# A change to a kernel

A Trainium2 kernel in Tile for eight cores. Each change is traced through the code before it is run; then its result is given, and at the end why.

## The inputs

From the reference program:

~~~python
kernel_name = 'mk_adj_ffn_d1_adj_r2_57984c'
~~~

The reference program's inputs, by name, type and shape, before any split over the cores:

~~~text
x: bfloat16 [4096, 128]
adj: bfloat16 [4096, 4096]
L0_gnn_kernel: bfloat16 [128, 128]
L0_gnn_bias: bfloat16 [128]
L0_gnn_beta: bfloat16 [4096]
L0_ffn_Wr: bfloat16 [128, 64]
L0_ffn_br: bfloat16 [64]
L0_ffn_W1: bfloat16 [64, 128, 256]
L0_ffn_b1: bfloat16 [64, 256]
L0_ffn_W2: bfloat16 [64, 256, 128]
L0_ffn_b2: bfloat16 [64, 128]
~~~

## The kernel

This version passes the check below.

~~~python
from concourse import mybir, bass
from concourse.libnrt import PhysicalAddress, get_dma_mask_from_physical, logical_to_physical_core_id
from concourse.masks import make_identity, make_upper_triangular
A = mybir.AluOpType
F = mybir.ActivationFunctionType
bf = mybir.dt.bfloat16
i32 = mybir.dt.int32
f32 = mybir.dt.float32
u32 = mybir.dt.uint32
C = 16
YW = 130
def input_shard_spec():
    rows = ("core_a", "core_b", "hbm")
    return {"x": (rows, None), "adj": (rows, None), "L0_gnn_beta": (rows,)}
def kernel(tc, ins, outs):
    nc = tc.nc
    out = outs[0]
    groups = [list(range(8))]
    with (
        tc.sbuf_pool(name="const", bufs=1) as cst,
        tc.sbuf_pool(name="work", bufs=1) as sb,
        tc.psum_pool(name="ps", bufs=1) as ps,
    ):
        gk = cst.tile([128, 128], bf, name="gk")
        x_lin = sb.tile([128, 4, 128], bf, name="x_lin")
        x_own = sb.tile([128, 4, 128], bf, name="x_own")
        adj = [sb.tile([128, 4096], bf, name=f"adj{t}") for t in range(2)]
        av = ins["adj"][0:256, :].rearrange("(p t) j -> p t j", t=2)
        def load_adj(q, t, h):
            q.dma_start(out=adj[t][:, h * 2048:(h + 1) * 2048], in_=av[:, t, h * 2048:(h + 1) * 2048])
        nc.scalar.dma_start(out=gk[:], in_=ins["L0_gnn_kernel"][:, :])
        nc.sync.dma_start(out=x_lin[:], in_=ins["x"].rearrange("(b p) f -> p b f", p=128))
        nc.scalar.preload_act_table_set("natural_log_exp_and_others")
        load_adj(nc.sync, 0, 0)
        nc.sync.dma_start(out=x_own[:].rearrange("p (h t) f -> p h t f", t=2), in_=ins["x"].rearrange("(h p t) f -> p h t f", h=2, t=2))
        beta_bf = cst.tile([128, 4], bf, name="beta_bf")
        nc.sync.dma_start(out=beta_bf[:].rearrange("p (h t) -> p h t", t=2), in_=ins["L0_gnn_beta"].rearrange("(h p t) -> p h t", h=2, t=2))
        wr_bf = cst.tile([128, 64], bf, name="wr_bf")
        nc.sync.dma_start(out=wr_bf[:], in_=ins["L0_ffn_Wr"][:, :])
        load_adj(nc.sync, 0, 1)
        nc.sync.dma_start(out=adj[1][:, 0:512], in_=av[:, 1, 0:512])
        gb = cst.tile([128, 128], bf, name="gb")
        def small_loads():
            nc.vector.memset(gb[0:1, 0:1], 0.0)
            nc.sync.dma_start(out=gb[:], in_=ins["L0_gnn_bias"][:].unsqueeze(0).to_broadcast([128, 128]))
            nc.sync.dma_start(out=br_bf[:], in_=ins["L0_ffn_br"][:].unsqueeze(0).to_broadcast([128, 64]))
            nc.sync.dma_start(out=b1r[:], in_=ins["L0_ffn_b1"][own8, :])
            nc.sync.dma_start(out=b2r[:], in_=ins["L0_ffn_b2"][own8, :])
        br_bf = cst.tile([128, 64], bf, name="br_bf")
        b1r = cst.tile([8, 256], bf, name="b1r")
        b2r = cst.tile([8, 128], bf, name="b2r")
        w1 = cst.tile([128, 8, 256], bf, name="w1")
        w2 = cst.tile([128, 8, 2, 128], bf, name="w2")
        sp_pid = nc.sync.partition_id()
        own8 = bass.ds(sp_pid * 8, 8)
        def load_w1():
            nc.sync.dma_start(out=w1[:], in_=ins["L0_ffn_W1"][own8, :, :].rearrange("e d h -> d e h"))
        def load_w2():
            nc.gpsimd.memset(w2[0:1, 0, 0, 0:1], 0.0)
            nc.sync.dma_start(out=w2[:], in_=ins["L0_ffn_W2"][own8, :, :].rearrange("e (p k) f -> p e k f", k=2))
        tailb = ps.tile([128, 4, 128], f32, name="tailb")
        turn = [0]
        own_tail = []
        def tail(w=128, b=0):
            if b == 2:
                if not own_tail:
                    own_tail.append(ps.tile([128, 4, 128], f32, name="pt", bufs=3))
                t = own_tail[0]
            else:
                t = tailb
            turn[0] += 1
            return t[:, turn[0] % 4, 0:w]
        def bank():
            return ps.tile([128, 512], f32, name="acc", bufs=2)
        warm = cst.tile([128, 128], bf, name="warm")
        idb = cst.tile([128, 128], bf, name="idb")
        eps = cst.tile([128, 1], f32, name="eps")
        cen = cst.tile([128, 128], bf, name="cen")
        idf = cst.tile([128, 128], f32, name="idf")
        tri = cst.tile([128, 128], bf, name="tri")
        iota_e = cst.tile([128, 64], f32, name="iota_e")
        iota_e1 = cst.tile([1, 64], f32, name="iota_e1")
        iota_c = cst.tile([128, 8, C, 8], bf, name="iota_c")
        ysend = sb.tile([128, 4, YW], bf, name="ysend")
        yself = sb.tile([128, 4, YW], bf, name="yself")
        def spin(n):
            idle = bank()
            for i in range(n):
                nc.tensor.matmul(idle[:, 0:128], lhsT=warm[:], rhs=warm[:], start=True, stop=True)
        def constants():
            nc.vector.memset(warm[:], 0.0)
            make_identity(nc, idb[:])
            nc.vector.memset(eps[:], 1e-5)
            nc.vector.memset(one[:], 1.0)
            nc.vector.memset(ysend[:, :, 128:YW], 1.0)
            for h in range(2):
                nc.gpsimd.memset(ev[h][:], 0.0)
            nc.vector.memset(yself[:, :, 128:YW], 1.0)
            spin(16)
            nc.vector.tensor_scalar(cen[:], idb[:], -1.0 / 128, None, op0=A.add)
        def more_constants():
            nc.gpsimd.tensor_copy(idf[:], idb[:])
            make_upper_triangular(nc, tri[:])
            nc.gpsimd.iota(iota_c[:], [[0, 8], [1, C], [0, 8]], base=1, channel_multiplier=0, allow_small_or_imprecise_dtypes=True)
            nc.gpsimd.iota(iota_e1[:], [[1, 64]], base=1, channel_multiplier=0, allow_small_or_imprecise_dtypes=True)
            nc.gpsimd.iota(iota_e[:], [[1, 64]], base=0, channel_multiplier=0, allow_small_or_imprecise_dtypes=True)
        def rstd_of(out_ap, var_ap):
            nc.scalar.activation(out_ap, var_ap, F.Ln, bias=eps[:, 0:1])
            nc.scalar.activation(out_ap, out_ap, F.Exp, scale=-0.5)
        yall = sb.tile([128, 8, 4 * YW], bf, name="yall")
        mk = lambda n: [sb.tile([128, 8, 2, C, 8], bf, name=f"{n}{h}") for h in range(2)]
        rx, sx, ry, sy = mk("rx"), mk("sx"), mk("ry"), mk("sy")
        ob = [sb.tile([128, 2, 128], bf, name=f"ob{h}") for h in range(2)]
        ev = [sb.tile([128, 8, 256], bf, name=f"ev{h}") for h in range(2)]
        flat = lambda t: t[:].rearrange("p r t c e -> p r (t c e)")
        xb = sb.tile([128, 4, 128], f32, name="xb")
        mv = sb.tile([128, 12, 2], f32, name="mv")
        rs = sb.tile([128, 12], f32, name="rs")
        kh = cst.tile([128, 128], bf, name="kh")
        kl = cst.tile([128, 128], bf, name="kl")
        wrc = cst.tile([128, 64], f32, name="wrc")
        xT = sb.tile([128, 512], bf, name="xT")
        def times_k(dst, cols, scale):
            pks = [ps.tile([128, 2, 128], f32, name="mm", bufs=2) for _ in range(2)]
            for b in range(4):
                pk = pks[b // 2][:, b % 2, :]
                nc.tensor.matmul(pk, lhsT=cols(b), rhs=kh[:], start=True, stop=False)
                nc.tensor.matmul(pk, lhsT=cols(b), rhs=kl[:], start=False, stop=True)
            for b in range(4):
                pk = pks[b // 2][:, b % 2, :]
                if b >= 2:
                    nc.scalar.activation(dst[:, b, 0:128], pk, F.Copy, scale=scale[:, b:b + 1])
                else:
                    nc.vector.tensor_scalar(dst[:, b, 0:128], pk, scale[:, b:b + 1], None, op0=A.mult)
        def four_stats(src, k):
            st = sb.tile([128, 4, 6], f32, name="st4", bufs=2)
            for b in range(4):
                nc.vector.bn_stats(st[:, b, :], src[:, b, :])
            for b in range(4):
                nc.vector.bn_aggr(mv[:, k + b, :], st[:, b, :])
        def own():
            pxT = ps.tile([128, 4, 128], bf, name="pt", bufs=3)
            pkc = tail()
            for b in range(4):
                nc.tensor.transpose(pxT[:, b, :], x_lin[:, b, :], idb[:])
            nc.tensor.matmul(pkc, lhsT=cen[:], rhs=gk[:], start=True, stop=True)
            nc.scalar.copy(xT[:], pxT[:].rearrange("p b q -> p (b q)"))
            st = sb.tile([128, 4, 6], f32, name="st4", bufs=2)
            for b in range(3):
                nc.vector.bn_stats(st[:, b, :], x_lin[:, b, :])
            nc.vector.tensor_copy(kh[:], pkc)
            nc.vector.bn_stats(st[:, 3, :], x_lin[:, 3, :])
            nc.vector.tensor_tensor(kl[:], pkc, kh[:], op=A.subtract)
            for b in range(4):
                nc.vector.bn_aggr(mv[:, b, :], st[:, b, :])
            rstd_of(rs[:, 0:4], mv[:, 0:4, 1])
            times_k(ysend, lambda b: xT[:, b * 128:(b + 1) * 128], rs[:, 0:4])
        def own_self():
            four_stats(x_own, 8)
            rstd_of(rs[:, 8:12], mv[:, 8:12, 1])
            times_k(yself, lambda b: xT[:].rearrange("f (h p t) -> f h t p", h=2, t=2)[:, b // 2, b % 2, :], rs[:, 8:12])
        beta = cst.tile([128, 4], f32, name="beta")
        br = cst.tile([128, 64], f32, name="br")
        dbeta = cst.tile([128, 4, 128], bf, name="dbeta")
        def own_rest():
            pw = tail(64)
            nc.tensor.matmul(pw, lhsT=cen[:], rhs=wr_bf[:], start=True, stop=True)
            nc.vector.tensor_copy(beta[:], beta_bf[:])
            for b in range(4):
                nc.vector.tensor_scalar(dbeta[:, b, :], idb[:], beta[:, b:b + 1], None, op0=A.mult)
            nc.vector.tensor_copy(wrc[:], pw)
            for b in range(4):
                nc.vector.tensor_tensor(xb[:, b, :], x_own[:, b, :], gb[:], op=A.add)
            nc.vector.tensor_copy(br[:], br_bf[:])
        aT = [sb.tile([128, 32, 128], bf, name=f"aT{t}") for t in range(2)]
        aT1 = sb.tile([128, 32, 256], bf, name="aTh")
        def T(b, g, dve):
            pt = ps.tile([128, 8, 128], bf, name="pt", bufs=3)
            for k in range(8):
                n = g * 8 + k
                nc.tensor.transpose(pt[:, k, :], adj[b][:, n * 128:(n + 1) * 128], idb[:])
            if dve:
                nc.vector.tensor_copy(aT[b][:, g * 8:(g + 1) * 8, :], pt[:])
            else:
                nc.scalar.copy(aT[b][:, g * 8:(g + 1) * 8, :], pt[:])
        def transposed_load(g):
            nc.sync.dma_start_transpose(aT1[:, g * 8:(g + 1) * 8, :], ins["adj"][256:512, g * 1024:(g + 1) * 1024])
        x1 = sb.tile([128, 4, 128], f32, name="x1")
        zb = sb.tile([128, 4, 128], bf, name="zb")
        sc = sb.tile([128, 4], f32, name="sc")
        S = [sb.tile([128, 8, C, 8], bf, name=f"S{b}") for b in range(4)]
        SG = [sb.tile([128, 8, C, 8], bf, name=f"SG{b}") for b in range(4)]
        m8 = sb.tile([128, 4, 8], f32, name="m8")
        lg = sb.tile([128, 4, 64], f32, name="lg")
        oh = sb.tile([128, 4, 2, 64], bf, name="oh")
        gt = sb.tile([128, 4, 64], bf, name="gt")
        gt2 = sb.tile([128, 4, 2, 64], bf, name="gt2")
        g = sb.tile([128, 3, 4], f32, name="g")
        gg = sb.tile([128, 4, 2], f32, name="gg")
        i8 = sb.tile([128, 4, 8], u32, name="i8")
        idx = sb.tile([128, 4, 2], f32, name="idx")
        one = cst.tile([128, 1], f32, name="one")
        sel = sb.tile([128, 4, 64], bf, name="sel")
        posm = sb.tile([128, 4, 64], bf, name="posm")
        accs = {}
        def Q(b, q):
            if q == 0:
                accs[b] = bank()
            pa = accs[b][:, 0:129]
            for n in range(q * 8, q * 8 + 8):
                r, c = divmod(n, 4)
                w = aT[b][:, n, :] if b < 2 else aT1[:, n, :].rearrange("p (q t) -> p t q", t=2)[:, b - 2, :]
                nc.tensor.matmul(pa, lhsT=w, rhs=yall[:, r, c * YW:c * YW + 129], start=(n == 0), stop=False)
            if q == 3:
                nc.tensor.matmul(pa, lhsT=dbeta[:, b, :], rhs=yself[:, b, 0:129], start=False, stop=True)
        def s0a(b):
            pa = accs.pop(b)
            nc.vector.reciprocal(sc[:, b:b + 1], pa[:, 128:129])
            nc.vector.scalar_tensor_tensor(x1[:, b, :], pa[:, 0:128], sc[:, b:b + 1], xb[:, b, :], op0=A.mult, op1=A.add)
        sts = {}
        def s0b(b):
            sts[b] = sb.tile([128, 6], f32, name="st", bufs=4)
            nc.vector.bn_stats(sts[b][:], x1[:, b, :])
        def s0c(b):
            nc.vector.bn_aggr(mv[:, 4 + b, :], sts.pop(b)[:])
        def s0(b):
            s0a(b), s0b(b), s0c(b)
        def over_slots(ap):
            return ap.rearrange("p (r e) -> p r e", r=8).unsqueeze(2).to_broadcast([128, 8, C, 8])
        pls = {}
        def s1a(b):
            pz = tail(128, b)
            nc.tensor.transpose(pz, x1[:, b, :], idf[:])
            pls[b] = sb.tile([128, 128], f32, name="xT1", bufs=2)
            nc.scalar.copy(pls[b][:], pz)
        def s1b(b):
            k = 4 + b
            rstd_of(rs[:, k:k + 1], mv[:, k, 1:2])
        def zs(b):
            k = 4 + b
            nc.gpsimd.tensor_scalar(zb[:, b, :], x1[:, b, :], mv[:, k, 0:1], rs[:, k:k + 1], op0=A.subtract, op1=A.mult)
        def s1(b):
            s1a(b), s1b(b), zs(b)
        def s2a(b):
            pl = tail(64, b)
            nc.tensor.matmul(pl, lhsT=pls.pop(b)[:], rhs=wrc[:], start=True, stop=True)
            pls[b] = pl
        def s2b(b):
            k = 4 + b
            nc.vector.scalar_tensor_tensor(lg[:, b, :], pls.pop(b), rs[:, k:k + 1], br[:], op0=A.mult, op1=A.add)
        def s2c(b):
            nc.vector.max(m8[:, b, :], lg[:, b, :])
        def s2d(b):
            nc.vector.tensor_scalar(sel[:, b, :], lg[:, b, :], m8[:, b, 1:2], None, op0=A.is_ge)
        def s2(b):
            s2a(b), s2b(b), s2c(b), s2d(b)
        def s3a(b):
            pr = tail(64, b)
            nc.tensor.matmul(pr, lhsT=tri[:], rhs=sel[:, b, :], start=True, stop=True)
            pls[b] = pr
        def s3b(b):
            nc.vector.tensor_tensor(posm[:, b, :], pls.pop(b), sel[:, b, :], op=A.mult)
        def s3c(b, rr=slice(0, 8)):
            nc.vector.tensor_tensor(S[b][:, rr], iota_c[:, rr], over_slots(posm[:, b, :])[:, rr], op=A.is_equal)
        def s3(b):
            s3a(b), s3b(b), s3c(b)
        def s4(b, on_dve=(False, False)):
            h, t = divmod(b, 2)
            for g in range(2):
                pd = bank() if b == 3 else ps.tile([128, 512], f32, name="mm", bufs=2)
                nc.tensor.matmul(pd[:], lhsT=zb[:, b, :],
                                 rhs=S[b][:, g * 4:(g + 1) * 4].rearrange("p r c e -> p (r c e)"), start=True, stop=True)
                d = sx[h][:, g * 4:(g + 1) * 4, t].rearrange("p r c e -> p r (c e)")
                if on_dve[g]:
                    nc.vector.tensor_copy(d, pd[:].rearrange("p (r f) -> p r f", r=4))
                else:
                    nc.scalar.copy(d, pd[:].rearrange("p (r f) -> p r f", r=4))
        G = [sb.tile([128, 8, 128], bf, name=f"G{b}") for b in range(4)]
        def pick(h):
            bs = slice(2 * h, 2 * h + 2)
            for b in (2 * h, 2 * h + 1):
                nc.vector.max_index(i8[:, b, :], m8[:, b, :], lg[:, b, :])
            nc.vector.tensor_copy(idx[:, bs], i8[:, bs, 0:2])
            nc.vector.tensor_tensor(
                oh[:, bs].rearrange("p t k e -> p (t k) e"),
                iota_e[:].unsqueeze(1).to_broadcast([128, 4, 64]),
                idx[:, bs].rearrange("p t k -> p (t k)").unsqueeze(2).to_broadcast([128, 4, 64]),
                op=A.is_equal,
            )
            nc.vector.tensor_tensor(g[:, 0, bs], m8[:, bs, 1], m8[:, bs, 0], op=A.subtract)
        def gates(h):
            bs = slice(2 * h, 2 * h + 2)
            nc.scalar.activation(g[:, 1, bs], g[:, 0, bs], F.Exp)
            nc.scalar.activation(g[:, 2, bs], g[:, 1, bs], F.Ln, bias=one[:, 0:1])
            nc.scalar.activation(gg[:, bs, 0], g[:, 2, bs], F.Exp, scale=-1.0)
            nc.gpsimd.tensor_tensor(gg[:, bs, 1], g[:, 1, bs], gg[:, bs, 0], op=A.mult)
            nc.gpsimd.tensor_tensor(
                gt2[:, bs].rearrange("p t k e -> p (t k) e"),
                oh[:, bs].rearrange("p t k e -> p (t k) e"),
                gg[:, bs].rearrange("p t k -> p (t k)").unsqueeze(2).to_broadcast([128, 4, 64]),
                op=A.mult,
            )
            nc.gpsimd.tensor_tensor(gt[:, bs], gt2[:, bs, 0, :], gt2[:, bs, 1, :], op=A.add)
        def gated(b, eng, rr=slice(0, 8)):
            eng.tensor_tensor(SG[b][:, rr], S[b][:, rr], over_slots(gt[:, b, :])[:, rr], op=A.mult)
        def prep_gate(b, eng):
            pg = ps.tile([128, 8, 128], bf, name="tailb") if b in (1, 3) else ps.tile([128, 8, 128], bf, name="pt", bufs=3)
            for r in range(8):
                nc.tensor.transpose(pg[:, r, :], SG[b][:, r].rearrange("p c e -> p (c e)"), idb[:])
            if eng is nc.scalar:
                eng.copy(G[b][:], pg[:])
            else:
                eng.tensor_copy(G[b][:], pg[:])
        bT = cst.tile([128, 3, 8], f32, name="bT")
        def biases():
            pb = ps.tile([128, 3, 8], bf, name="pt", bufs=3)
            for k in range(2):
                nc.tensor.transpose(pb[:, k, :], b1r[:].rearrange("e (h k) -> e k h", k=2)[:, k, :], idb[0:8, 0:8])
            nc.tensor.transpose(pb[:, 2, :], b2r[:], idb[0:8, 0:8])
            nc.vector.tensor_copy(bT[:], pb[:])
        hTs = {}
        def EA(h, e, act):
            mvg = rx[h][:, :, :, :, e].rearrange("p r t c -> p (r t c)")
            ph = ps.tile([128, 2, 256], f32, name="pt", bufs=3)
            hT = sb.tile([128, 2, 256], bf, name="hT", bufs=6)
            w1e = w1[:, e, :].rearrange("p (m k) -> p k m", k=2)
            for k in range(2):
                nc.tensor.matmul(ph[:, k, :], lhsT=w1e[:, k, :], rhs=mvg, start=True, stop=True)
            for k, act in enumerate(act if isinstance(act, tuple) else (act, act)):
                if act:
                    nc.scalar.activation(hT[:, k, :], ph[:, k, :], F.Relu, bias=bT[:, k, e:e + 1])
                else:
                    nc.vector.tensor_scalar(hT[:, k, :], ph[:, k, :], bT[:, k, e:e + 1], 0.0, op0=A.add, op1=A.max)
            hTs[h, e] = hT
        def EB(h, e, act):
            hT = hTs.pop((h, e))
            py = (bank() if e % 2 else ps.tile([128, 512], f32, name="mm", bufs=2))[:, 0:256]
            for k in range(2):
                nc.tensor.matmul(py, lhsT=w2[:, e, k, :], rhs=hT[:, k, :], start=(k == 0), stop=(k == 1))
            d = sy[h][:, :, :, :, e].rearrange("p r t c -> p (r t c)")
            if not act:
                nc.vector.tensor_scalar(d, py, bT[:, 2, e:e + 1], None, op0=A.add)
            else:
                nc.scalar.activation(d, py, F.Identity, bias=bT[:, 2, e:e + 1])
        ybs = {}
        def CT(b, split=True):
            h, t = divmod(b, 2)
            yb = sb.tile([128, 8, 128], bf, name="yb", bufs=2)
            parts = []
            for name, bufs, rr in (("pt", 3, range(0, 5)), ("mm", 2, range(5, 8))) if split else (("pt", 3, range(0, 8)),):
                py = ps.tile([128, len(rr), 128], bf, name=name, bufs=bufs)
                for j, r in enumerate(rr):
                    nc.tensor.transpose(py[:, j, :], ry[h][:, r, t].rearrange("p c e -> p (c e)"), idb[:])
                parts.append(py)
            ybs[b] = yb, parts
        def CE(b):
            yb, parts = ybs[b]
            if len(parts) == 1:
                nc.vector.tensor_copy(yb[:], parts[0][:])
            else:
                nc.vector.tensor_copy(yb[:, 0:5, :], parts[0][:])
                nc.scalar.copy(yb[:, 5:8, :], parts[1][:])
            ybs[b] = yb
        def CM(b):
            h, t = divmod(b, 2)
            po = bank()[:, 0:128]
            yb = ybs.pop(b)
            for i, r in enumerate(range(8)):
                nc.tensor.matmul(po, lhsT=G[b][:, r, :], rhs=yb[:, r, :], start=(i == 0), stop=(i == 7))
            nc.vector.tensor_tensor(ob[h][:, t, :], po, x1[:, b, :], op=A.add)
        cmax = sb.tile([1, 64], f32, name="cmax")
        ov = sb.tile([1, 64], f32, name="ov")
        past = sb.tile([128, 256], bf, name="past")
        excess = sb.tile([128, 1], f32, name="excess")
        flag = sb.tile([1, 1], i32, name="flag")
        cnt = sb.tile([1, 1], f32, name="cnt")
        nov = sb.tile([1, 1], i32, name="nov")
        def counts():
            pc = ps.tile([128, 512], f32, name="tailb")[0:1, 0:256]
            nc.tensor.matmul(pc, lhsT=tri[:, 127:128], rhs=sel[:].rearrange("p b e -> p (b e)"), start=True, stop=True)
            return pc
        def find_overflow():
            nc.gpsimd.tensor_scalar(past[:], posm[:].rearrange("p b e -> p (b e)"), -float(C), 0.0, op0=A.add, op1=A.max)
        def sum_overflow(last):
            pf = ps.tile([128, 512], f32, name="tailb")
            if last:
                nc.tensor.matmul(pf[0:1, 0:1], lhsT=excess[:], rhs=one[:], start=True, stop=True)
                nc.vector.tensor_scalar(flag[:], pf[0:1, 0:1], 1.0, None, op0=A.min)
            else:
                for k in range(2):
                    nc.tensor.matmul(pf[:, 0:1], lhsT=past[:, k * 128:(k + 1) * 128], rhs=tri[:, 127:128], start=(k == 0), stop=(k == 1))
                nc.vector.tensor_copy(excess[:], pf[:, 0:1])
        def overflow(some):
            with tc.If(some > 0):
                nc.vector.tensor_reduce(cmax[:], counts().rearrange("p (b e) -> p e b", b=4), axis=mybir.AxisListType.X, op=A.max)
                nc.vector.scalar_tensor_tensor(ov[:], cmax[:], C + 0.5, iota_e1[:], op0=A.is_gt, op1=A.mult)
                nc.vector.tensor_scalar(cmax[:], cmax[:], C + 0.5, None, op0=A.is_gt)
                nc.vector.tensor_reduce(cnt[:], cmax[:], axis=mybir.AxisListType.X, op=A.add)
                nc.vector.tensor_copy(nov[:], cnt[:])
                n = nc.values_load(nov[:], min_val=0, max_val=64)
                gov = sb.tile([128, 4, 64], f32, name="gov")
                zT = sb.tile([128, 512], bf, name="zT")
                pz = ps.tile([128, 4, 128], bf, name="pt", bufs=3)
                for b in range(4):
                    nc.tensor.transpose(pz[:, b, :], zb[:, b, :], idb[:])
                nc.vector.tensor_copy(zT[:], pz[:].rearrange("p b q -> p (b q)"))
                nc.vector.scalar_tensor_tensor(gov[:], posm[:], C + 0.5, gt[:], op0=A.is_gt, op1=A.mult)
                with tc.For_i(0, n, 1):
                    top = sb.tile([1, 8], f32, name="top")
                    topb = sb.tile([1, 1], bf, name="topb")
                    at = sb.tile([1, 1], i32, name="at")
                    nc.vector.max(top[:], ov[:])
                    nc.vector.tensor_copy(topb[:], top[:, 0:1])
                    nc.vector.tensor_scalar(at[:], top[:, 0:1], -1.0, None, op0=A.add)
                    nc.vector.scalar_tensor_tensor(ov[:], ov[:], top[:, 0:1], ov[:], op0=A.is_lt, op1=A.mult)
                    e = nc.values_load(at[:], engines=[mybir.EngineType.SP], min_val=0, max_val=63)
                    u1 = sb.tile([128, 256], bf, name="u1")
                    u2 = sb.tile([128, 2, 128], bf, name="u2")
                    c1b = sb.tile([128, 2], bf, name="c1b")
                    c1 = sb.tile([128, 2], f32, name="c1")
                    c2 = sb.tile([128, 128], bf, name="c2")
                    nc.sync.dma_start(out=u1[:], in_=ins["L0_ffn_W1"][bass.ds(e, 1), :, :].rearrange("o d h -> d (o h)"))
                    nc.sync.dma_start(out=u2[:], in_=ins["L0_ffn_W2"][bass.ds(e, 1), :, :].rearrange("o (p k) f -> p (o k) f", k=2))
                    nc.sync.dma_start(out=c1b[:], in_=ins["L0_ffn_b1"][bass.ds(e, 1), :].rearrange("o (p k) -> p (o k)", k=2))
                    nc.sync.dma_start(out=c2[:], in_=ins["L0_ffn_b2"][bass.ds(e, 1), :].to_broadcast([128, 128]))
                    pe = ps.tile([128, 512], f32, name="tailb")[:, 0:1]
                    col = sb.tile([128, 1], f32, name="col")
                    nc.tensor.matmul(pe, lhsT=tri[0:1, :], rhs=topb[:], start=True, stop=True)
                    nc.vector.tensor_scalar(col[:], pe, -1.0, None, op0=A.add)
                    one_e = sb.tile([128, 64], f32, name="one_e")
                    mine = sb.tile([128, 4, 64], f32, name="mine")
                    wt = sb.tile([128, 4], f32, name="wt")
                    nc.vector.tensor_scalar(one_e[:], iota_e[:], col[:, 0:1], None, op0=A.is_equal)
                    nc.vector.tensor_tensor(mine[:], gov[:], one_e[:].unsqueeze(1).to_broadcast([128, 4, 64]), op=A.mult)
                    nc.vector.tensor_reduce(wt[:], mine[:], axis=mybir.AxisListType.X, op=A.add)
                    nc.vector.tensor_copy(c1[:], c1b[:])
                    hO = sb.tile([128, 2, 512], bf, name="hO")
                    u1k = u1[:].rearrange("p (m k) -> p k m", k=2)
                    for k in range(2):
                        ph = bank()
                        nc.tensor.matmul(ph[:], lhsT=u1k[:, k, :], rhs=zT[:], start=True, stop=True)
                        nc.scalar.activation(hO[:, k, :], ph[:], F.Relu, bias=c1[:, k:k + 1])
                    py = ps.tile([128, 4, 128], f32, name="pt", bufs=3)
                    for b in range(4):
                        for k in range(2):
                            nc.tensor.matmul(py[:, b, :], lhsT=hO[:, k, b * 128:(b + 1) * 128], rhs=u2[:, k, :], start=(k == 0), stop=(k == 1))
                    yO = sb.tile([128, 4, 128], f32, name="yO")
                    nc.vector.tensor_tensor(yO[:], py[:], c2[:].unsqueeze(1).to_broadcast([128, 4, 128]), op=A.add)
                    for b in range(4):
                        nc.vector.scalar_tensor_tensor(x1[:, b, :], yO[:, b, :], wt[:, b:b + 1], x1[:, b, :], op0=A.mult, op1=A.add)
        E = mybir.EngineType
        D, ACT = False, True
        def gather(cc, dst, src, s):
            inc = cc.remote_dma_broadcast_einops(dst, src, remote_sem=cc.sems[s], repeat="R p f -> S p R f")
            cc.wait_inc(cc.sems[s], inc, acquire=[dst])
        def to_first(cc, dst, src, s):
            for arm in tc.SwitchCoreId([E.Pool], n=128):
                rank = arm.logical % 8
                chip = arm.logical - rank
                phys = [logical_to_physical_core_id(chip + r, arm.node_id_4) for r in range(8)]
                masks = [get_dma_mask_from_physical(p, phys[0]) for p in phys]
                pa = PhysicalAddress.from_phys(phys[0], node_id=arm.node_id_4)
                cc.remote_dma(dst[:, rank, :], src, remote_sem=cc.sems[s], pid=pa.pnc, routing_id=pa.rid, dma_engine_mask=masks[rank])
                if rank == 0:
                    cc.wait_inc(cc.sems[s], sum(m.bit_count() for m in masks), acquire=[dst])
        def a2a(cc, dst, src, s):
            inc = cc.remote_dma_broadcast_einops(flat(dst), flat(src), remote_sem=cc.sems[s], rearrange="R p S f -> S p R f")
            cc.wait_inc(cc.sems[s], inc, acquire=[flat(dst)])
        with tc.manual_schedule(engines={E.PE, E.DVE, E.Activation, E.Pool, E.SP}):
            with tc.collective(replica_groups=groups, shared_outs=[yall[:]], sems=1) as ca:
                constants()
                own()
                small_loads()
                gather(ca, yall[:], ysend[:].rearrange("p b f -> p (b f)"), 0)
            T(0, 0, True)
            own_self()
            T(0, 1, False)
            nc.scalar.dma_start(out=adj[1][:, 512:2048], in_=av[:, 1, 512:2048])
            T(0, 2, True), T(0, 3, False)
            more_constants()
            own_rest()
            nc.sync.dma_start_transpose(aT[1][:, 16:32, :], av[:, 1, 2048:4096])
            for g4 in range(4):
                transposed_load(g4)
            load_w1()
            spin(10)
            for q in range(4):
                Q(0, q)
            s0(0)
            T(1, 0, True)
            s1(0)
            T(1, 1, False)
            Q(1, 0)
            s2(0)
            Q(1, 1)
            s3(0)
            Q(1, 2), Q(1, 3)
            s0(1)
            Q(2, 0)
            s1(1)
            Q(3, 0)
            s2(1)
            s4(0, (False, False))
            s3(1)
            biases()
            Q(2, 1), Q(3, 1)
            pick(0)
            s4(1, (False, True))
            Q(2, 2)
            with tc.collective(
                replica_groups=groups,
                shared_outs=[flat(rx[0]), flat(rx[1]), flat(ry[0]), flat(ry[1]), ev[0][:], ev[1][:]],
                sems=6,
            ) as cc:
                a2a(cc, rx[0], sx[0], 0)
                load_w2()
                gates(0)
                lo, hi = slice(0, 4), slice(4, 8)
                Q(2, 3)
                s0(2)
                Q(3, 2), Q(3, 3)
                s1a(2), s1b(2)
                s0(3)
                gated(0, nc.gpsimd, lo)
                zs(2)
                s2a(2)
                s1a(3), s1b(3)
                zs(3)
                gated(0, nc.gpsimd, hi)
                s2b(2), s2c(2), s2d(2)
                EA(0, 0, ACT)
                s2a(3)
                s3a(2)
                s2b(3), s3b(2), s2c(3)
                s3c(2, lo)
                s2d(3)
                EA(0, 1, ACT)
                s3a(3)
                s3c(2, hi), s3b(3), s3c(3, lo), s3c(3, hi)
                s4(2, (False, False))
                s4(3, (False, True))
                a2a(cc, rx[1], sx[1], 1)
                gated(1, nc.gpsimd)
                for n in range(2, 14):
                    EA(n // 8, n % 8, n % 2 == 0)
                    if n == 3:
                        prep_gate(0, nc.vector)
                    if n > 2:
                        EB((n - 3) // 8, (n - 3) % 8, n not in (3, 9, 11, 13))
                    if n == 4:
                        pick(1)
                        find_overflow()
                    if n == 6:
                        prep_gate(1, nc.vector)
                    if n == 7:
                        gates(1)
                        gated(2, nc.gpsimd)
                    if n == 10:
                        a2a(cc, ry[0], sy[0], 2)
                        gated(3, nc.gpsimd)
                    if n in (8, 10):
                        sum_overflow(n == 10)
                    if n == 13:
                        some = nc.values_load(flag[:], min_val=0, max_val=1)
                EA(1, 6, ACT)
                EB(1, 3, ACT)
                EA(1, 7, (D, ACT))
                EB(1, 4, D)
                EB(1, 5, ACT)
                EB(1, 6, D)
                EB(1, 7, ACT)
                CT(0, False)
                a2a(cc, ry[1], sy[1], 3)
                overflow(some)
                CE(0)
                CT(1)
                CE(1)
                prep_gate(2, nc.scalar)
                CM(0)
                prep_gate(3, nc.vector)
                CM(1)
                ovw = out.rearrange("(r h p t) f -> h p r (t f)", r=8, h=2, t=2)
                to_first(cc, ev[0][:], ob[0][:].rearrange("p b f -> p (b f)"), 4)
                with tc.If(sp_pid == 0):
                    nc.sync.dma_start(out=ovw[0], in_=ev[0][:])
                CT(2), CE(2)
                CT(3), CE(3)
                CM(2), CM(3)
                to_first(cc, ev[1][:], ob[1][:].rearrange("p b f -> p (b f)"), 5)
                with tc.If(sp_pid == 0):
                    nc.sync.dma_start(out=ovw[1], in_=ev[1][:])
~~~

## The check

Each version is built for the chip and then run in the instruction-level simulator with its race detector on. The run must end, and the outputs must be finite and agree with the reference within bounds. A version can fail by a data race, a semaphore race, a deadlock, NaN or inf, wrong values, a read of memory that it has not written, or a refusal by the build. The simulator fills memory that was never written with NaN and refuses most reads of bytes that still belong to an earlier tile. Tile gives a tile its slot at its first write; tiles of one tag take their slots in the order in which the code first writes them, while other ready work may be reordered; a deadlock over slots is found when the kernel is built. The race detector takes semaphore waits and drains, with what follows from them, as order. Queue order serves between TensorE's matmuls and transposes, except in the row-tile case below; on another engine it does not order a compute instruction's write after an earlier compute instruction's read, whatever the distance. It also counts as data races, when nothing orders them, two engines on one PSUM bank and 32-partition quadrant, reads included; two matmuls from different row tiles of one tiling mode into one bank and quadrant; and two Pool instructions in which different Q7 cores both read or both write the same 16 partitions, the cores being counted from each operand's start partition. A wait on an engine's compute instruction covers its earlier compute instructions. Most reads of SBUF or PSUM bytes last written under another tensor's name are refused, padding included.

## Change 1, to the kernel above

~~~diff
--- before.py
+++ after.py
@@ -303,10 +303,13 @@
             nc.gpsimd.tensor_tensor(gt[:, bs], gt2[:, bs, 0, :], gt2[:, bs, 1, :], op=A.add)
         def gated(b, eng, rr=slice(0, 8)):
             eng.tensor_tensor(SG[b][:, rr], S[b][:, rr], over_slots(gt[:, b, :])[:, rr], op=A.mult)
-        def prep_gate(b, eng):
-            pg = ps.tile([128, 8, 128], bf, name="tailb") if b in (1, 3) else ps.tile([128, 8, 128], bf, name="pt", bufs=3)
+        def gate_turned(b):
+            pg = ps.tile([128, 8, 128], bf, name="tailb") if b in (1, 2) else ps.tile([128, 8, 128], bf, name="pt", bufs=3)
             for r in range(8):
                 nc.tensor.transpose(pg[:, r, :], SG[b][:, r].rearrange("p c e -> p (c e)"), idb[:])
+            return pg
+        def prep_gate(b, eng, pg=None):
+            pg = pg or gate_turned(b)
             if eng is nc.scalar:
                 eng.copy(G[b][:], pg[:])
             else:
@@ -326,7 +329,7 @@
             w1e = w1[:, e, :].rearrange("p (m k) -> p k m", k=2)
             for k in range(2):
                 nc.tensor.matmul(ph[:, k, :], lhsT=w1e[:, k, :], rhs=mvg, start=True, stop=True)
-            for k, act in enumerate(act if isinstance(act, tuple) else (act, act)):
+            for k in range(2):
                 if act:
                     nc.scalar.activation(hT[:, k, :], ph[:, k, :], F.Relu, bias=bT[:, k, e:e + 1])
                 else:
@@ -545,14 +548,14 @@
                     EA(n // 8, n % 8, n % 2 == 0)
                     if n == 3:
                         prep_gate(0, nc.vector)
-                    if n > 2:
+                    if 2 < n < 13:
                         EB((n - 3) // 8, (n - 3) % 8, n not in (3, 9, 11, 13))
-                    if n == 4:
+                    if n == 3:
                         pick(1)
                         find_overflow()
+                    if n == 5:
+                        prep_gate(1, nc.vector)
                     if n == 6:
-                        prep_gate(1, nc.vector)
-                    if n == 7:
                         gates(1)
                         gated(2, nc.gpsimd)
                     if n == 10:
@@ -563,9 +566,11 @@
                     if n == 13:
                         some = nc.values_load(flag[:], min_val=0, max_val=1)
                 EA(1, 6, ACT)
+                EB(1, 2, ACT)
+                EA(1, 7, D)
                 EB(1, 3, ACT)
-                EA(1, 7, (D, ACT))
                 EB(1, 4, D)
+                g2 = gate_turned(2)
                 EB(1, 5, ACT)
                 EB(1, 6, D)
                 EB(1, 7, ACT)
@@ -573,11 +578,12 @@
                 a2a(cc, ry[1], sy[1], 3)
                 overflow(some)
                 CE(0)
+                prep_gate(2, nc.scalar, g2)
                 CT(1)
                 CE(1)
-                prep_gate(2, nc.scalar)
+                g3 = gate_turned(3)
                 CM(0)
-                prep_gate(3, nc.vector)
+                prep_gate(3, nc.vector, g3)
                 CM(1)
                 ovw = out.rearrange("(r h p t) f -> h p r (t f)", r=8, h=2, t=2)
                 to_first(cc, ev[0][:], ob[0][:].rearrange("p b f -> p (b f)"), 4)
~~~

### Trace

1. The diff in order.
 - `prep_gate` is split. `gate_turned(b)` allocates the PSUM tile, writes eight transposes and returns it. Tag "tailb" is now used for b in (1, 2); before it was (1, 3). b = 0 and 3 take tag "pt", bufs=3.
 - `EA` loses its tuple form; one `act` serves both k.
 - In the n loop, `EB` runs only for 2 < n < 13, `pick(1)` and `find_overflow()` move from n == 4 to n == 3, `prep_gate(1, ...)` from 6 to 5, `gates(1)` and `gated(2, ...)` from 7 to 6.
 - After the loop, `EB(1, 2, ACT)` is added, and `EA(1, 7, D)` moves before `EB(1, 3, ACT)`. `g2 = gate_turned(2)` stands between `EB(1, 4, D)` and `EB(1, 5, ACT)`.
 - After `overflow(some)`: `prep_gate(2, nc.scalar, g2)` follows `CE(0)`, and `g3 = gate_turned(3)` precedes `CM(0)`.

2. `EA` with a plain bool. Is a tuple still passed anywhere? The calls are `EA(0, 0, ACT)`, `EA(0, 1, ACT)`, `EA(n // 8, n % 8, n % 2 == 0)`, `EA(1, 6, ACT)` and `EA(1, 7, D)`, all bools. For `D`, both halves of hT are written by `nc.vector.tensor_scalar` from PSUM with pointer scalar `bT`, an operand form already used for odd n. This closes.

3. The hT ring, bufs=6. Numbering experts 8h+e: at n = 3 tiles 0 to 3 exist and `EB` consumes 0. At n = 12 `EA` makes 12 and `EB` consumes 9. At n = 13 `EA` makes 13 and no `EB` runs, leaving 10 to 13. `EA(1, 6)` makes 14, so five are live. `EB(1, 2)` consumes 10, `EA(1, 7)` makes 15, again five live (11 to 15). Then 11, 12, 13, 14 and 15 are consumed. Every key is popped exactly once, and the live count stays at or below 6. Closed.

4. The `EB` outputs. `EB(1, 2, ACT)` takes "mm" since e is even; its expert was formerly done at n == 13 with act False, now on ScalarE. `F.Identity` with bias is the same sum. All of sy[1] is written before `a2a(cc, ry[1], sy[1], 3)`, e = 0 and 1 coming at n = 11 and 12. Closed.

5. `pick(1)` at n == 3. It reads `m8` and `lg` for b = 2, 3, written by `s2b`, `s2c` before `s4(2, ...)`. `find_overflow` reads `posm` for all b; `s3b(3)` precedes the loop. On Pool it now follows `gated(1, nc.gpsimd)`, and precedes `gates(1)` at n == 6. `gates(1)` reads `g[:, 0, 2:4]` and `oh` from `pick(1)` at n == 3. Producers come earlier in program order, and Tile adds the waits. Closed.

6. `prep_gate(1, nc.vector)` at n == 5. It reads `SG[1]`, whose writer `gated(1, nc.gpsimd)` stands before the loop. The tailb tile is written by PE and read by the Vector copy in the same call. The next tailb tile is `sum_overflow(False)` at n == 8, then the one at n == 10; each is read by a Vector instruction right after it is written. The slot is free when the loop ends.

7. `pg = pg or gate_turned(b)`. With `None` the tile is made; a passed tile is taken as true if its class gives no length or truth method, which no line shows. Taken as intended here.

8. `g2 = gate_turned(2)`. First its inputs: `SG[2]` comes from `gated(2, nc.gpsimd)` at n == 6, whole. The tile is `ps.tile([128, 8, 128], bf, name="tailb")`: 1024 bf16 = 2048 bytes, one bank. The pool is opened with `bufs=1`, and no tailb call passes bufs, so the tag has one slot. Count of banks: tailb 1, pt 3, acc 2, mm 2, total 8, all of PSUM per the Trainium skill's page on PSUM, so a second tailb slot has no room either.

9. The life of g2. First write: the transposes after `EB(1, 4, D)`. Only reader: `eng.copy(G[b][:], pg[:])` in `prep_gate(2, nc.scalar, g2)`, which stands after `overflow(some)` and `CE(0)`. Does any other tailb tile get its first write in between? `overflow` opens `with tc.If(some > 0):`, and its first line calls `counts()`, which does `pc = ps.tile([128, 512], f32, name="tailb")[0:1, 0:256]` and a matmul into it. In the loop, `pe = ps.tile([128, 512], f32, name="tailb")[:, 0:1]` is another. Both are in code order after g2's write and before g2's read.

10. Can the slot be released in time? The counts tile needs the one tailb slot, held by g2 until ScalarE's copy into `G[2]`. That copy is written after the If block. The block is under `tc.manual_schedule(engines={E.PE, E.DVE, E.Activation, E.Pool, E.SP})`, which names Activation, so program order is kept there; an If block is also scheduled as one unit that outside instructions cannot enter. Inside the block ScalarE has its own work (`nc.scalar.activation(hO...)`), so its copy of g2 comes after the block. Thus the counts matmul waits on the copy, and the copy waits behind the block that holds the matmul. Does a run with `some == 0` escape? Slots are assigned when the kernel is built, for instructions in the block whether taken or not, so a runtime flag does not help. The cycle stays.

11. Comparison with the old code: `prep_gate(2, nc.scalar)` made and drained its tile wholly after `overflow`, on pt, and no tailb tile was live across the If. The pt tag across overflow holds only CT(0)'s tile, leaving two of three for `pz` and `py`; that closes.

12. Remaining: `g3` on pt after `CT(1)` and `CE(1)`, read by Vector in `prep_gate(3, nc.vector, g3)`. Only `CM(0)` lies between, on acc, so its slots do not meet. `SG[3]` is from n == 10. Closed.

13. Weighing: reordering of experts, picks and the hT ring is sound. The fault met first is g2 holding the single tailb slot across `overflow`, whose own tailb tile must be written before g2 is read. It is certain on every schedule and should show as a slot deadlock at the build, before anything runs.

Verdict before the run: it deadlocks (chance of passing: 4 in 100).

### Result

The version deadlocked.

~~~text
concourse.bass_interp.DeadlockException: Deadlock detected!
Tile tailb_899 (needed by I-898, BassTileConditionalBlock from kernel.py::397) is waiting for a slot of tag 'tailb' (without tag= or offset=, a tile's tag is its name) of pool 'ps' (bufs=1); all of that tag's slots are held by tailb_865.
If the tiles on a line above must be live at the same time, raise bufs= for their tag or give some of them another tag.
Core 0, ins I-1000, InstTensorCopy from kernel.py::362 deadlocked waiting for instruction I-898, BassTileConditionalBlock from kernel.py::397 to start in instruction I-1000
Core 0, ins I-1001, InstTensorCopy from kernel.py::314 deadlocked waiting for instruction I-898, BassTileConditionalBlock from kernel.py::397 to start in instruction I-1001
Core 0, ins I-1004, InstMatmult from kernel.py::356 deadlocked waiting for instruction I-923, InstMatmult from kernel.py::408 to start in instruction I-1004
Core 0, ins I-1004, InstMatmult from kernel.py::356 deadlocked waiting for instruction I-986, InstMatmult from kernel.py::449 to start in instruction I-1004
Core 0, ins I-1004, InstMatmult from kernel.py::356 deadlocked waiting for instruction I-898, BassTileConditionalBlock from kernel.py::397 to start in instruction I-1004
Core 0, ins I-1005, InstMatmult from kernel.py::356 deadlocked waiting for instruction I-1004, InstMatmult from kernel.py::356 to start in instruction I-1005
Core 0, ins I-1005, InstMatmult from kernel.py::356 deadlocked waiting for instruction I-923, InstMatmult from kernel.py::408 to start in instruction I-1005
Core 0, ins I-1005, InstMatmult from kernel.py::356 deadlocked waiting for instruction I-986, InstMatmult from kernel.py::449 to start in instruction I-1005
Core 0, ins I-1006, InstMatmult from kernel.py::356 deadlocked waiting for instruction I-1004, InstMatmult from kernel.py::356 to start in instruction I-1006
Core 0, ins I-1006, InstMatmult from kernel.py::356 deadlocked waiting for instruction I-9
~~~

## Trying a fix

Steps 9 and 10 found it: tailb_865 is `g2`, tailb_899 the first "tailb" tile of block I-898, and I-1001 the ScalarE copy behind it. `g2` needs another tag across `overflow`; "pt" has room and keeps the early transposes. `g3` returns to "tailb", free by then.

~~~diff
--- before.py
+++ after.py
@@ -305,5 +305,5 @@
             eng.tensor_tensor(SG[b][:, rr], S[b][:, rr], over_slots(gt[:, b, :])[:, rr], op=A.mult)
         def gate_turned(b):
-            pg = ps.tile([128, 8, 128], bf, name="tailb") if b in (1, 2) else ps.tile([128, 8, 128], bf, name="pt", bufs=3)
+            pg = ps.tile([128, 8, 128], bf, name="tailb") if b in (1, 3) else ps.tile([128, 8, 128], bf, name="pt", bufs=3)
             for r in range(8):
                 nc.tensor.transpose(pg[:, r, :], SG[b][:, r].rearrange("p c e -> p (c e)"), idb[:])
~~~

With `g2` on "pt", the block finds "tailb" free. The risk moves to "pt": `g2` and the tile of `CT(0, False)` hold two of three slots, leaving one for `pz` and then `py`. `pz` is drained into `zT` before the loop, so one slot suffices, as it already does for `counts()` and `pe` on "tailb". The tiles of `EA` are drained earlier, and the bank total stays 8. A hidden second fault looks unlikely. Chance of passing: 90 in 100.

The patched version deadlocked.

~~~text
concourse.bass_interp.DeadlockException: Deadlock detected!
Tile pt_922 (needed by I-898, BassTileConditionalBlock from kernel.py::397) is waiting for a slot of tag 'pt' (without tag= or offset=, a tile's tag is its name) of pool 'ps' (bufs=3); only 2 of that tag's slots are held (by pt_865, pt_887), but this control-flow block can't start until as many are free as its body uses.
If the tiles on a line above must be live at the same time, raise bufs= for their tag or give some of them another tag.
Core 0, ins I-1000, InstTensorCopy from kernel.py::362 deadlocked waiting for instruction I-898, BassTileConditionalBlock from kernel.py::397 to start in instruction I-1000
Core 0, ins I-1001, InstTensorCopy from kernel.py::314 deadlocked waiting for instruction I-898, BassTileConditionalBlock from kernel.py::397 to start in instruction I-1001
[cut]
~~~

### A second try, on top of the first

The run shows that the first cause held, since "tailb" is gone from the message, but the patch fell short: it moved `g2` to a tag that the block also needs. Two "pt" slots are held: pt_865 is `g2` and pt_887 is likely the tile of `CT(0, False)`. Their readers, I-1001 and I-1000, wait for block I-898. The body makes `pz` and `py` on "pt", and the message says that the block starts only with as many slots free as its body uses. One of three was free, so counting `pz` and `py` as sharers of one slot was wrong. One repair is to hold `g2` on a tag that the body does not use. Only "mm" qualifies, as the body takes "tailb", "pt" and, by `bank()`, "acc".

~~~diff
--- before.py
+++ after.py
@@ -305,5 +305,5 @@
             eng.tensor_tensor(SG[b][:, rr], S[b][:, rr], over_slots(gt[:, b, :])[:, rr], op=A.mult)
         def gate_turned(b):
-            pg = ps.tile([128, 8, 128], bf, name="tailb") if b in (1, 3) else ps.tile([128, 8, 128], bf, name="pt", bufs=3)
+            pg = ps.tile([128, 8, 128], bf, name="tailb") if b in (1, 3) else ps.tile([128, 8, 128], bf, name="mm" if b else "pt", bufs=2 if b else 3)
             for r in range(8):
                 nc.tensor.transpose(pg[:, r, :], SG[b][:, r].rearrange("p c e -> p (c e)"), idb[:])
~~~

Across the block "pt" holds only the tile of `CT(0, False)`, as in the kernel that passes, and "tailb" is free. On "mm", `g2` takes one of two slots. `EB(1, 6, D)` uses the other once the tile of `EB(1, 4, D)` is drained, and `CT(1)` comes after the copy of `g2` in code. The tile fills one 2 KiB bank, so the total stays 8. A fault hidden by the two deadlocks is the remaining risk. Chance of passing: 91 in 100.

The patched version passed the check.

The run confirms that holding `g2` on "mm" ends both deadlocks; the patched version was not run on a chip. This cures the fault for the check. `g2` gives up "tailb" and takes one of the two "mm" slots, which leaves `EB(1, 6, D)` the other; moving `g3` off "pt" was never tested alone. Draining `g2` before `overflow(some)` would be another repair. The first try's "one slot suffices" is false for "pt": one was free and the block stayed blocked.

## Why change 1 failed

The deciding rule, from the messages with the code: under a `manual_schedule` that names the reader's engine, a tile that is read only after a control-flow block must not hold a slot that the block needs. The first message shows it on a tag with one slot. The second adds that the block starts only with as many slots free as its body uses, so a tag with a free slot can still be too full. In the first kernel `prep_gate(2, nc.scalar)` wrote and read its tile wholly after `overflow`, on "pt".

On a chip. The build stops while the instructions are being ordered, so no program exists and nothing reaches a chip.

The trace in hindsight. Step 10 decided it, on the counts in steps 8 and 9, and the first message bears it out. A deadlock over slots is found when the kernel is built, so the value that `some` would take does not matter.

Step 11 already held the count that the first try missed: "pt" across `overflow` has the tile of `CT(0, False)` and two slots left for `pz` and `py`. One tile more on "pt" leaves too few, as the second message shows.

Step 7 rested on a guess about the tile's truth value; the patched version keeps `pg = pg or gate_turned(b)` and passes. The hT ring in step 3 and the earlier `pick(1)` in step 5 also stand in it. `g3` in step 12 keeps its place there but is on "tailb" instead of "pt".

To carry over. When a change splits the writing of a pool tile from its reading, list every tile of the same tag first written between the two, including those inside an If block that may not be taken. Outside a block, a tile that is drained before the next one is written can pass its slot on. For a block, leave free as many slots of each tag as its body uses. That is not always one for each tile: the body's `counts()` and `pe` tiles manage with the single "tailb" slot, while `pz` and `py` on "pt" needed more than the one that was free.
